# A change to a kernel

A Trainium2 kernel in Tile. Each change is traced through the code before it is run; then its result is given, and at the end why.

## The kernel

This version passes the check below.

~~~python
from contextlib import ExitStack
import concourse.bass as bass
import concourse.tile as tile
from concourse import mybir
from concourse._compat import with_exitstack
from concourse.masks import make_identity
F32 = mybir.dt.float32
AF = mybir.ActivationFunctionType
ALU = mybir.AluOpType
AX = mybir.AxisListType
PSUM = bass.MemoryType.PSUM
DRAM = bass.MemoryType.DRAM
P = 128
EPS = 1e-5
SLOPE = 0.01
BIG = 1e16
FMAX = 3.4028234663852886e38
@with_exitstack
def kernel_body(
    ctx: ExitStack,
    tc: tile.TileContext,
    x: bass.AP,
    adj: bass.AP,
    w0: bass.AP,
    b0: bass.AP,
    src_proj: bass.AP,
    trg_proj: bass.AP,
    wks: bass.AP,
    wqs: bass.AP,
    wvs: bass.AP,
    wo: bass.AP,
    out: bass.AP,
):
    nc = tc.nc
    N, DM = x.shape
    H, D = src_proj.shape[1:]
    HD = H * D
    NB = N // P
    KC = DM // P
    HC = HD // P
    HG = H // 2
    GW = HG * D
    RPT = P // H
    assert DM == 512 and HD == 512 and N % 2048 == 0
    const = ctx.enter_context(tc.tile_pool(name="const", bufs=1))
    dram = ctx.enter_context(tc.tile_pool(name="dram", bufs=1, space=DRAM))
    ident = const.tile([P, P], F32, name="ident")
    make_identity(nc, ident)
    eps = const.tile([P, 1], F32, name="eps")
    nc.gpsimd.memset(eps, EPS)
    d1_d = dram.tile([P, NB, HD], F32, name="d1_d")
    trg_d = dram.tile([NB * H, P], F32, name="trg_d")
    x1_d = dram.tile([N, DM], F32, name="x1_d")
    q_d = dram.tile([P, HC, N], F32, name="q_d")
    def normed(pool, xt):
        stats = pool.tile([P, 6], F32, name="stats")
        nc.vector.bn_stats(stats, xt)
        mv = pool.tile([P, 2], F32, name="mv")
        nc.vector.bn_aggr(mv, stats)
        rstd = pool.tile([P, 1], F32, name="rstd")
        nc.scalar.activation(rstd, mv[:, 1:2], AF.Sqrt, bias=eps)
        nc.vector.reciprocal(rstd, rstd)
        hn = pool.tile([P, DM], F32, name="hn")
        nc.vector.tensor_scalar(hn, xt, mv[:, 0:1], rstd, ALU.subtract, ALU.mult)
        return hn
    l0 = ExitStack()
    keep = l0.enter_context(tc.tile_pool(name="l0keep", bufs=1))
    src = keep.tile([P, NB, H], F32, name="src")
    with tc.tile_pool(name="p0c", bufs=1) as pc, tc.tile_pool(name="p0", bufs=3) as pw, tc.tile_pool(
        name="p0t", bufs=3, space=PSUM
    ) as pst, tc.tile_pool(name="p0m", bufs=3, space=PSUM) as psm:
        wn = pc.tile([P, HC, DM], F32, name="wn")
        nc.sync.dma_start(wn, w0.rearrange("(c p) i -> p c i", p=P))
        bb = pc.tile([P, HD], F32, name="bb")
        nc.sync.dma_start(bb, b0.partition_broadcast(P))
        proj = pc.tile([P, 2, HD], F32, name="proj")
        nc.sync.dma_start(proj[:, 0, :], src_proj.rearrange("x h d -> (x h d)").partition_broadcast(P))
        nc.sync.dma_start(proj[:, 1, :], trg_proj.rearrange("x h d -> (x h d)").partition_broadcast(P))
        trg = pc.tile([P, NB, H], F32, name="trg")
        wt = pc.tile([P, KC, HD], F32, name="wt")
        for kc in range(KC):
            tp = pst.tile([P, 512], F32, tag="tp", name="wtp")
            for c in range(HC):
                nc.tensor.transpose(tp[:, bass.ts(c, P)], wn[:, c, bass.ts(kc, P)], ident)
            nc.vector.tensor_copy(wt[:, kc, :], tp)
        for rb in range(NB):
            xt = pw.tile([P, DM], F32, name="xt")
            nc.sync.dma_start(xt, x[bass.ts(rb, P), :])
            hn = normed(pw, xt)
            tp = pst.tile([P, 512], F32, tag="tp", name="htp")
            for kc in range(KC):
                nc.tensor.transpose(tp[:, bass.ts(kc, P)], hn[:, bass.ts(kc, P)], ident)
            hT = pw.tile([P, DM], F32, name="hT")
            nc.scalar.activation(hT, tp, AF.Relu)
            mp = psm.tile([P, HD], F32, name="mp")
            for kc in range(KC):
                nc.tensor.matmul(
                    mp, lhsT=hT[:, bass.ts(kc, P)], rhs=wt[:, kc, :],
                    start=(kc == 0), stop=(kc == KC - 1),
                )
            d1 = pw.tile([P, HD], F32, name="d1")
            nc.vector.tensor_add(d1, mp, bb)
            nc.sync.dma_start(d1_d[:, rb, :], d1)
            pr = pw.tile([P, 2, HD], F32, name="pr")
            for s in range(2):
                nc.gpsimd.tensor_mul(pr[:, s, :], d1, proj[:, s, :])
            for s, dst in ((0, src), (1, trg)):
                nc.vector.tensor_reduce(
                    dst[:, rb, :], pr[:, s, :].rearrange("p (h d) -> p h d", d=D), AX.X, ALU.add
                )
        trg_rows = trg.rearrange("p rb h -> p (rb h)")
        for k in range(NB // RPT):
            tp = pst.tile([P, 512], F32, tag="tp", name="ttp")
            nc.tensor.transpose(tp[:, :P], trg_rows[:, bass.ts(k, P)], ident)
            tt = pw.tile([P, P], F32, name="tt")
            nc.vector.tensor_copy(tt, tp[:, :P])
            nc.sync.dma_start(trg_d[bass.ts(k, P), :], tt)
    HALF = N // 2
    with tc.tile_pool(name="a0k", bufs=1) as pk, tc.tile_pool(name="a0a", bufs=4) as pa, tc.tile_pool(
        name="a0t", bufs=5
    ) as pt, tc.tile_pool(name="a0p", bufs=3) as pp, tc.tile_pool(name="a0s", bufs=3) as psb, tc.tile_pool(
        name="a0tr", bufs=3, space=PSUM
    ) as ptr, tc.tile_pool(name="a0o", bufs=2, space=PSUM) as po:
        def scores0(trg_b, adj_rows, src_col):
            ts_, nm2, sm2 = [], psb.tile([P, 2], F32, name="nm2"), psb.tile([P, 2], F32, name="sm2")
            for f in range(2):
                t = pt.tile([P, HALF], F32, name="t")
                nc.scalar.activation(t, trg_b[:, bass.ts(f, HALF)], AF.Identity, bias=src_col)
                nc.vector.scalar_tensor_tensor(t, t, SLOPE, t, ALU.mult, ALU.max)
                nc.vector.tensor_tensor_reduce(
                    out=t, in0=t, in1=adj_rows[f], scale=-1.0, scalar=FMAX,
                    op0=ALU.add, op1=ALU.min, accum_out=nm2[:, f : f + 1],
                )
                ts_.append(t)
            nm = psb.tile([P, 1], F32, name="nm")
            nc.vector.tensor_reduce(nm, nm2, AX.X, ALU.min)
            for f in range(2):
                nc.scalar.activation(
                    ts_[f], ts_[f], AF.Exp, bias=nm, scale=-1.0, accum_out=sm2[:, f : f + 1]
                )
            return ts_, sm2
        def gather0(g, rb, hh, xt, v, ts_, sm2):
            o = po.tile([P, D], F32, name="o")
            nq = N // 1024
            for q in range(nq):
                tr = ptr.tile([P, 1024], F32, name="tr")
                per = nq // 2
                for j in range(8):
                    nc.tensor.transpose(
                        tr[:, bass.ts(j, P)],
                        ts_[q // per][:, bass.ds((q % per) * 1024 + j * P, P)], ident,
                    )
                pT = pp.tile([P, 1024], F32, name="pT")
                if q % 4 == 3:
                    nc.vector.tensor_copy(pT, tr)
                else:
                    nc.scalar.copy(pT, tr)
                for j in range(8):
                    mb = q * 8 + j
                    nc.tensor.matmul(
                        o, lhsT=pT[:, bass.ts(j, P)], rhs=v[:, mb, bass.ts(hh, D)],
                        start=(mb == 0), stop=(mb == NB - 1),
                    )
            den = psb.tile([P, 1], F32, name="den")
            nc.vector.tensor_reduce(den, sm2, AX.X, ALU.add)
            nc.vector.reciprocal(den, den)
            cols = xt[:, bass.ts(hh, D)]
            nc.vector.scalar_tensor_tensor(cols, o, den, cols, ALU.mult, ALU.add)
            if hh == HG - 1:
                nc.sync.dma_start(x1_d[bass.ts(rb, P), bass.ts(g, GW)], xt)
        pending = None
        for g in range(2):
            trg_b = []
            v = pk.tile([P, NB, GW], F32, name="v")
            for hh in range(HG):
                tb = pk.tile([P, N], F32, tag=f"tb{hh}", name=f"tb{hh}")
                nc.sync.dma_start(
                    tb.rearrange("p (rb n) -> p rb n", n=P),
                    trg_d.rearrange("(rb h) n -> h rb n", h=H)[g * HG + hh].partition_broadcast(P),
                )
                trg_b.append(tb)
            nc.sync.dma_start(v, d1_d[:, :, bass.ts(g, GW)])
            for rb in range(NB):
                halves = []
                for f in range(2):
                    a = pa.tile([P, HALF], F32, name="a")
                    nc.sync.dma_start(a, adj[bass.ts(rb, P), bass.ts(f, HALF)])
                    halves.append(a)
                xt = psb.tile([P, GW], F32, name="xt")
                nc.sync.dma_start(xt, x[bass.ts(rb, P), bass.ts(g, GW)])
                for hh in range(HG):
                    ts_, sm2 = scores0(trg_b[hh], halves, src[:, rb, g * HG + hh : g * HG + hh + 1])
                    if pending is not None:
                        gather0(*pending)
                    pending = (g, rb, hh, xt, v, ts_, sm2)
        gather0(*pending)
    l0.close()
    kv = ctx.enter_context(tc.tile_pool(name="kv", bufs=1))
    kT = kv.tile([P, HC, N], F32, name="kT")
    vv = kv.tile([P, NB, HD], F32, name="vv")
    with tc.tile_pool(name="p2c", bufs=1) as pc, tc.tile_pool(name="p2", bufs=2) as pw, tc.tile_pool(
        name="p2b", bufs=2
    ) as pb, tc.tile_pool(name="p2t", bufs=3, space=PSUM) as pst, tc.tile_pool(
        name="p2m", bufs=4, space=PSUM
    ) as psm:
        ws = []
        for nm_, w in (("wk", wks), ("wq", wqs), ("wv", wvs)):
            wt = pc.tile([P, KC, HD], F32, name=nm_)
            for h in range(H):
                nc.scalar.dma_start(
                    wt[:, :, bass.ts(h, D)], w[h].rearrange("(kc p) d -> p kc d", p=P)
                )
            ws.append(wt)
        wk, wq, wv = ws
        for nb in range(N // 512):
            hT = pb.tile([P, KC, 512], F32, name="hT")
            for j in range(4):
                rb = nb * 4 + j
                xt = pw.tile([P, DM], F32, name="xt")
                nc.sync.dma_start(xt, x1_d[bass.ts(rb, P), :])
                hn = normed(pw, xt)
                tp = pst.tile([P, KC, P], F32, name="tp")
                for kc in range(KC):
                    nc.tensor.transpose(tp[:, kc, :], hn[:, bass.ts(kc, P)], ident)
                nc.scalar.activation(hT[:, :, bass.ts(j, P)], tp, AF.Relu)
            qs = pb.tile([P, HC, 512], F32, name="qs")
            for c in range(HC):
                for w, kind in ((wk, 0), (wq, 1)):
                    mp = psm.tile([P, 512], F32, tag="mp", name="mp")
                    for kc in range(KC):
                        nc.tensor.matmul(
                            mp, lhsT=w[:, kc, bass.ts(c, P)], rhs=hT[:, kc, :],
                            start=(kc == 0), stop=(kc == KC - 1),
                        )
                    if kind == 0:
                        nc.vector.tensor_copy(kT[:, c, bass.ts(nb, 512)], mp)
                    else:
                        nc.scalar.mul(qs[:, c, :], mp, -1.0 / D**0.5)
            nc.sync.dma_start(q_d[:, :, bass.ts(nb, 512)], qs)
            for j in range(4):
                mp = psm.tile([P, 512], F32, tag="mp", name="mpv")
                for kc in range(KC):
                    nc.tensor.matmul(
                        mp, lhsT=hT[:, kc, bass.ts(j, P)], rhs=wv[:, kc, :],
                        start=(kc == 0), stop=(kc == KC - 1),
                    )
                nc.vector.tensor_copy(vv[:, nb * 4 + j, :], mp)
    CH = 1024
    NCH = N // CH
    with tc.tile_pool(name="a1k", bufs=1) as pk, tc.tile_pool(name="a1a", bufs=NCH + 1) as pa, tc.tile_pool(
        name="a1t", bufs=2 * NCH
    ) as pt, tc.tile_pool(name="a1p", bufs=3) as pp, tc.tile_pool(name="a1q", bufs=2) as pq, tc.tile_pool(
        name="a1x", bufs=1
    ) as px, tc.tile_pool(name="a1s", bufs=3) as psb, tc.tile_pool(
        name="a1sc", bufs=2, space=PSUM
    ) as psc, tc.tile_pool(name="a1tr", bufs=2, space=PSUM) as ptr, tc.tile_pool(
        name="a1o", bufs=2, space=PSUM
    ) as po:
        wot = pk.tile([P, HC, DM], F32, name="wot")
        nc.scalar.dma_start(wot, wo.rearrange("h d o -> (h d) o").rearrange("(c p) o -> p c o", p=P))
        def penalties(rb):
            pen = []
            for c in range(NCH):
                a = pa.tile([P, CH], F32, name="a")
                nc.sync.dma_start(a, adj[bass.ts(rb, P), bass.ts(c, CH)])
                if rb * P // CH == c:
                    diag = a[:, bass.ds(rb * P - c * CH, P)]
                    nc.vector.tensor_max(diag, diag, ident)
                nc.vector.tensor_scalar_max(a, a, 0.0)
                nc.gpsimd.tensor_scalar(a, a, -1.0, -BIG, ALU.add, ALU.mult)
                pen.append(a)
            return pen
        def scores1(qT, pen, h):
            c0, r0 = h // 2, (h % 2) * D
            ts_ = []
            nm4 = psb.tile([P, NCH], F32, name="nm4")
            sm4 = psb.tile([P, NCH], F32, name="sm4")
            for c in range(NCH):
                sc = psc.tile([P, CH], F32, name="sc")
                for j in range(CH // 512):
                    nc.tensor.matmul(
                        sc[:, bass.ts(j, 512)],
                        lhsT=qT[r0 : r0 + D, c0, :],
                        rhs=kT[r0 : r0 + D, c0, bass.ds(c * CH + j * 512, 512)],
                        start=True, stop=True,
                    )
                t = pt.tile([P, CH], F32, name="t")
                nc.vector.tensor_tensor_reduce(
                    out=t, in0=sc, in1=pen[c], scale=1.0, scalar=FMAX,
                    op0=ALU.add, op1=ALU.min, accum_out=nm4[:, c : c + 1],
                )
                ts_.append(t)
            nm = psb.tile([P, 1], F32, name="nm")
            nc.vector.tensor_reduce(nm, nm4, AX.X, ALU.min)
            for c in range(NCH):
                nc.scalar.activation(
                    ts_[c], ts_[c], AF.Exp, bias=nm, scale=-1.0, accum_out=sm4[:, c : c + 1]
                )
            return ts_, sm4
        def gather1(att, h, ts_, sm4):
            o = po.tile([P, 512], F32, tag="o", name="o")
            for q in range(N // 512):
                tr = ptr.tile([P, 512], F32, tag="tr", name="tr")
                for j in range(4):
                    nc.tensor.transpose(
                        tr[:, bass.ts(j, P)], ts_[q // 2][:, bass.ds((q % 2) * 512 + j * P, P)], ident
                    )
                pT = pp.tile([P, 512], F32, name="pT")
                if q % 2:
                    nc.vector.tensor_copy(pT, tr)
                else:
                    nc.scalar.copy(pT, tr)
                for j in range(4):
                    mb = q * 4 + j
                    nc.tensor.matmul(
                        o[:, :D], lhsT=pT[:, bass.ts(j, P)], rhs=vv[:, mb, bass.ts(h, D)],
                        start=(mb == 0), stop=(mb == NB - 1),
                    )
            den = psb.tile([P, 1], F32, name="den")
            nc.vector.tensor_reduce(den, sm4, AX.X, ALU.add)
            nc.vector.reciprocal(den, den)
            nc.vector.tensor_scalar_mul(att[:, bass.ts(h, D)], o[:, :D], den)
        def project(rb, att):
            xt = px.tile([P, DM], F32, name="xt")
            nc.sync.dma_start(xt, x1_d[bass.ts(rb, P), :])
            tr = ptr.tile([P, 512], F32, tag="tr", name="atr")
            for c in range(HC):
                nc.tensor.transpose(tr[:, bass.ts(c, P)], att[:, bass.ts(c, P)], ident)
            aT = px.tile([P, HD], F32, name="aT")
            nc.scalar.copy(aT, tr)
            o = po.tile([P, 512], F32, tag="o", name="oo")
            for c in range(HC):
                nc.tensor.matmul(
                    o, lhsT=aT[:, bass.ts(c, P)], rhs=wot[:, c, :], start=(c == 0), stop=(c == HC - 1)
                )
            nc.vector.tensor_add(xt, xt, o)
            nc.sync.dma_start(out[bass.ts(rb, P), :], xt)
        pending = done = None
        for rb in range(NB):
            qT = pq.tile([P, HC, P], F32, name="qT")
            nc.sync.dma_start(qT, q_d[:, :, bass.ts(rb, P)])
            pen = penalties(rb)
            att = pq.tile([P, HD], F32, name="att")
            for h in range(H):
                ts_, sm4 = scores1(qT, pen, h)
                if pending is not None:
                    gather1(*pending[1:])
                    if done is not None:
                        project(*done)
                        done = None
                    if h == 0:
                        done = pending[:2]
                pending = (rb, att, h, ts_, sm4)
        gather1(*pending[1:])
        if done is not None:
            project(*done)
        project(*pending[:2])
_INS = [
    "x", "adj", "L0_gnn_W", "L0_gnn_b", "L0_gnn_src_proj", "L0_gnn_trg_proj",
    "L1_gnn_Wks", "L1_gnn_Wqs", "L1_gnn_Wvs", "L1_gnn_Wo",
]
def kernel(**inputs):
    import numpy as _np
    import concourse.bacc as _bacc
    import concourse.tile as _tile
    from concourse import mybir as _mybir
    from concourse.bass_utils import run_bass_kernel_spmd as _run
    nc = _bacc.Bacc("TRN2", target_bir_lowering=False, num_devices=1)
    arrays, args = {}, []
    for name in _INS:
        a = _np.ascontiguousarray(inputs[name])
        arrays[f"in_{name}_dram"] = a
        args.append(nc.dram_tensor(f"in_{name}_dram", a.shape, _mybir.dt.from_np(a.dtype), kind="ExternalInput").ap())
    shape = tuple(inputs["x"].shape)
    args.append(nc.dram_tensor("out_0_dram", shape, F32, kind="ExternalOutput").ap())
    with _tile.TileContext(nc) as tc:
        kernel_body(tc, *args)
    r = _run(nc, [arrays], core_ids=[0])
    return r.results[0]["out_0_dram"]
~~~

## The check

Each version is built for the chip and then run in the instruction-level simulator with its race detector on. The run must end, and the outputs must be finite and agree with the reference within bounds. A version can fail by a data race, a semaphore race, a deadlock, NaN or inf, wrong values, a read of memory that it has not written, or a refusal by the build. The simulator fills memory that was never written with NaN and refuses most reads of bytes that still belong to an earlier tile. Tile gives a tile its slot at its first write; tiles of one tag take their slots in the order in which the code first writes them, while other ready work may be reordered; a deadlock over slots is found when the kernel is built. The race detector takes semaphore waits and drains, with what follows from them, as order. Queue order serves between TensorE's matmuls and transposes, except in the row-tile case below; on another engine it does not order a compute instruction's write after an earlier compute instruction's read, whatever the distance. It also counts as data races, when nothing orders them, two engines on one PSUM bank and 32-partition quadrant, reads included; two matmuls from different row tiles of one tiling mode into one bank and quadrant; and two Pool instructions in which different Q7 cores both read or both write the same 16 partitions, the cores being counted from each operand's start partition. A wait on an engine's compute instruction covers its earlier compute instructions. Most reads of SBUF or PSUM bytes last written under another tensor's name are refused, padding included.

## Change 1, to the kernel above

~~~diff
--- before.py
+++ after.py
@@ -195,9 +195,9 @@
                     pending = (g, rb, hh, xt, v, ts_, sm2)
         gather0(*pending)
     l0.close()
-    kv = ctx.enter_context(tc.tile_pool(name="kv", bufs=1))
-    kT = kv.tile([P, HC, N], F32, name="kT")
-    vv = kv.tile([P, NB, HD], F32, name="vv")
+    k_d = dram.tile([P, HC, N], F32, name="k_d")
+    v_d = dram.tile([P, NB, HD], F32, name="v_d")
+    att_d = dram.tile([N, HD], F32, name="att_d")
     with tc.tile_pool(name="p2c", bufs=1) as pc, tc.tile_pool(name="p2", bufs=2) as pw, tc.tile_pool(
         name="p2b", bufs=2
     ) as pb, tc.tile_pool(name="p2t", bufs=3, space=PSUM) as pst, tc.tile_pool(
@@ -224,6 +224,7 @@
                     nc.tensor.transpose(tp[:, kc, :], hn[:, bass.ts(kc, P)], ident)
                 nc.scalar.activation(hT[:, :, bass.ts(j, P)], tp, AF.Relu)
             qs = pb.tile([P, HC, 512], F32, name="qs")
+            ks = pb.tile([P, HC, 512], F32, name="ks")
             for c in range(HC):
                 for w, kind in ((wk, 0), (wq, 1)):
                     mp = psm.tile([P, 512], F32, tag="mp", name="mp")
@@ -233,10 +234,12 @@
                             start=(kc == 0), stop=(kc == KC - 1),
                         )
                     if kind == 0:
-                        nc.vector.tensor_copy(kT[:, c, bass.ts(nb, 512)], mp)
+                        nc.vector.tensor_copy(ks[:, c, :], mp)
                     else:
                         nc.scalar.mul(qs[:, c, :], mp, -1.0 / D**0.5)
             nc.sync.dma_start(q_d[:, :, bass.ts(nb, 512)], qs)
+            nc.sync.dma_start(k_d[:, :, bass.ts(nb, 512)], ks)
+            vs = pb.tile([P, 4, HD], F32, name="vs")
             for j in range(4):
                 mp = psm.tile([P, 512], F32, tag="mp", name="mpv")
                 for kc in range(KC):
@@ -244,117 +247,220 @@
                         mp, lhsT=hT[:, kc, bass.ts(j, P)], rhs=wv[:, kc, :],
                         start=(kc == 0), stop=(kc == KC - 1),
                     )
-                nc.vector.tensor_copy(vv[:, nb * 4 + j, :], mp)
+                nc.vector.tensor_copy(vs[:, j, :], mp)
+            nc.sync.dma_start(v_d[:, bass.ts(nb, 4), :], vs)
     CH = 1024
     NCH = N // CH
-    with tc.tile_pool(name="a1k", bufs=1) as pk, tc.tile_pool(name="a1a", bufs=NCH + 1) as pa, tc.tile_pool(
-        name="a1t", bufs=2 * NCH
-    ) as pt, tc.tile_pool(name="a1p", bufs=3) as pp, tc.tile_pool(name="a1q", bufs=2) as pq, tc.tile_pool(
-        name="a1x", bufs=1
-    ) as px, tc.tile_pool(name="a1s", bufs=3) as psb, tc.tile_pool(
-        name="a1sc", bufs=2, space=PSUM
-    ) as psc, tc.tile_pool(name="a1tr", bufs=2, space=PSUM) as ptr, tc.tile_pool(
-        name="a1o", bufs=2, space=PSUM
+    GR = 2
+    NG = NB // GR
+    STEPS = GR * NCH
+    MB = NB // STEPS
+    LEAD = STEPS + 1
+    PR = 2 * D
+    with tc.tile_pool(name="a1w", bufs=1) as pk, tc.tile_pool(name="a1kv", bufs=NCH) as pkv, tc.tile_pool(
+        name="a1a", bufs=9
+    ) as pa, tc.tile_pool(name="a1t", bufs=24) as pt, tc.tile_pool(name="a1p", bufs=7) as pp, tc.tile_pool(
+        name="a1q", bufs=3
+    ) as pq, tc.tile_pool(name="a1x", bufs=1) as px, tc.tile_pool(name="a1s", bufs=12) as psb, tc.tile_pool(
+        name="a1sc", bufs=3, space=PSUM
+    ) as psc, tc.tile_pool(name="a1tr", bufs=4, space=PSUM) as ptr, tc.tile_pool(
+        name="a1o", bufs=1, space=PSUM
     ) as po:
         wot = pk.tile([P, HC, DM], F32, name="wot")
         nc.scalar.dma_start(wot, wo.rearrange("h d o -> (h d) o").rearrange("(c p) o -> p c o", p=P))
-        def penalties(rb):
-            pen = []
-            for c in range(NCH):
-                a = pa.tile([P, CH], F32, name="a")
-                nc.sync.dma_start(a, adj[bass.ts(rb, P), bass.ts(c, CH)])
-                if rb * P // CH == c:
-                    diag = a[:, bass.ds(rb * P - c * CH, P)]
-                    nc.vector.tensor_max(diag, diag, ident)
-                nc.vector.tensor_scalar_max(a, a, 0.0)
-                nc.gpsimd.tensor_scalar(a, a, -1.0, -BIG, ALU.add, ALU.mult)
-                pen.append(a)
-            return pen
-        def scores1(qT, pen, h):
-            c0, r0 = h // 2, (h % 2) * D
-            ts_ = []
-            nm4 = psb.tile([P, NCH], F32, name="nm4")
-            sm4 = psb.tile([P, NCH], F32, name="sm4")
-            for c in range(NCH):
-                sc = psc.tile([P, CH], F32, name="sc")
-                for j in range(CH // 512):
+        class Group:
+            def __init__(self, c, g):
+                self.c, self.g = c, g
+                self.t = {}
+                self.nm = {}
+                self.sm = {}
+                self.pT = {}
+        kv = {c: ([], []) for c in range(HC)}
+        def load_keys(c, q):
+            k = pkv.tile([P, CH], F32, name="kc")
+            nc.sync.dma_start(k, k_d[:, c, bass.ts(q, CH)])
+            kv[c][0].append(k)
+        def load_values(c, q):
+            v = pkv.tile([P, CH // P, PR], F32, name="vc")
+            nc.sync.dma_start(v, v_d[:, bass.ts(q, CH // P), bass.ts(c, PR)])
+            kv[c][1].append(v)
+        def load_queries(G):
+            G.q = pq.tile([P, GR * P], F32, name="q")
+            nc.sync.dma_start(G.q, q_d[:, G.c, bass.ts(G.g, GR * P)])
+        def penalty(G, r, q):
+            rb = G.g * GR + r
+            a = pa.tile([P, CH], F32, name="a")
+            nc.sync.dma_start(a, adj[bass.ts(rb, P), bass.ts(q, CH)])
+            if rb * P // CH == q:
+                diag = a[:, bass.ds(rb * P - q * CH, P)]
+                nc.gpsimd.tensor_scalar(diag, diag, 0.0, None, ALU.max)
+                nc.vector.tensor_max(diag, diag, ident)
+            nc.gpsimd.tensor_scalar(a, a, 0.0, -1.0, ALU.max, ALU.add)
+            nc.gpsimd.tensor_scalar(a, a, -BIG, None, ALU.mult)
+            return a
+        def scores(G, r, q, half):
+            if half == 0:
+                G.t[r, q] = [pt.tile([P, CH], F32, name="t") for _ in range(2)]
+                if q == 0:
+                    G.nm[r] = [psb.tile([P, 2 * NCH], F32, name="nm8") for _ in range(2)]
+            ks = kv[G.c][0]
+            sc = [psc.tile([P, 512], F32, name="sc") for _ in range(2)]
+            for h in range(2):
+                nc.tensor.matmul(
+                    sc[h],
+                    lhsT=G.q[h * D : (h + 1) * D, bass.ts(r, P)],
+                    rhs=ks[q][h * D : (h + 1) * D, bass.ts(half, 512)],
+                    start=True, stop=True,
+                )
+            return sc
+        def masked(G, r, q, half, sc, a):
+            for h in range(2):
+                cols = bass.ts(half, 512)
+                nc.vector.tensor_tensor_reduce(
+                    out=G.t[r, q][h][:, cols], in0=sc[h], in1=a[:, cols], scale=1.0, scalar=FMAX,
+                    op0=ALU.add, op1=ALU.min, accum_out=G.nm[r][h][:, 2 * q + half : 2 * q + half + 1],
+                )
+        def smallest(G, r):
+            for h in range(2):
+                nm = psb.tile([P, 1], F32, name="nm")
+                nc.vector.tensor_reduce(nm, G.nm[r][h], AX.X, ALU.min)
+                G.nm[r, h] = nm
+                G.sm[r, h] = psb.tile([P, NCH], F32, name="sm4")
+        def exps(G, r, q):
+            for h in range(2):
+                t = G.t[r, q][h]
+                nc.scalar.activation(
+                    t, t, AF.Exp, bias=G.nm[r, h], scale=-1.0, accum_out=G.sm[r, h][:, q : q + 1]
+                )
+        def turned(G, i):
+            trs = []
+            for b in range(MB):
+                mb = i * MB + b
+                q, at = mb * P // CH, mb * P % CH
+                tr = ptr.tile([P, 512], F32, tag="tr", name="tr")
+                for h in range(2):
+                    for r in range(GR):
+                        nc.tensor.transpose(
+                            tr[:, bass.ts(h * GR + r, P)], G.t[r, q][h][:, bass.ds(at, P)], ident
+                        )
+                trs.append(tr)
+            return trs
+        def taken(G, i, trs, b):
+            pT = pp.tile([P, 512], F32, name="pT")
+            if b == MB - 1:
+                nc.vector.tensor_copy(pT, trs[b])
+            else:
+                nc.scalar.copy(pT, trs[b])
+            G.pT[i, b] = pT
+        def weighted(G, i):
+            vs = kv[G.c][1]
+            if i == 0:
+                G.o = po.tile([P, GR * P], F32, name="o")
+            for b in range(MB):
+                mb = i * MB + b
+                q, at = mb * P // CH, mb % (CH // P)
+                pT = G.pT.pop((i, b))
+                for h in range(2):
                     nc.tensor.matmul(
-                        sc[:, bass.ts(j, 512)],
-                        lhsT=qT[r0 : r0 + D, c0, :],
-                        rhs=kT[r0 : r0 + D, c0, bass.ds(c * CH + j * 512, 512)],
-                        start=True, stop=True,
-                    )
-                t = pt.tile([P, CH], F32, name="t")
-                nc.vector.tensor_tensor_reduce(
-                    out=t, in0=sc, in1=pen[c], scale=1.0, scalar=FMAX,
-                    op0=ALU.add, op1=ALU.min, accum_out=nm4[:, c : c + 1],
-                )
-                ts_.append(t)
-            nm = psb.tile([P, 1], F32, name="nm")
-            nc.vector.tensor_reduce(nm, nm4, AX.X, ALU.min)
-            for c in range(NCH):
-                nc.scalar.activation(
-                    ts_[c], ts_[c], AF.Exp, bias=nm, scale=-1.0, accum_out=sm4[:, c : c + 1]
-                )
-            return ts_, sm4
-        def gather1(att, h, ts_, sm4):
-            o = po.tile([P, 512], F32, tag="o", name="o")
-            for q in range(N // 512):
-                tr = ptr.tile([P, 512], F32, tag="tr", name="tr")
-                for j in range(4):
-                    nc.tensor.transpose(
-                        tr[:, bass.ts(j, P)], ts_[q // 2][:, bass.ds((q % 2) * 512 + j * P, P)], ident
-                    )
-                pT = pp.tile([P, 512], F32, name="pT")
-                if q % 2:
-                    nc.vector.tensor_copy(pT, tr)
-                else:
-                    nc.scalar.copy(pT, tr)
-                for j in range(4):
-                    mb = q * 4 + j
-                    nc.tensor.matmul(
-                        o[:, :D], lhsT=pT[:, bass.ts(j, P)], rhs=vv[:, mb, bass.ts(h, D)],
+                        G.o[h * D : (h + 1) * D, :],
+                        lhsT=vs[q][:, at, bass.ts(h, D)],
+                        rhs=pT[:, bass.ts(h, GR * P)],
                         start=(mb == 0), stop=(mb == NB - 1),
                     )
-            den = psb.tile([P, 1], F32, name="den")
-            nc.vector.tensor_reduce(den, sm4, AX.X, ALU.add)
+        def finish(G):
+            oT = px.tile([P, GR * P], F32, name="oT")
+            nc.scalar.copy(oT, G.o)
+            den = psb.tile([P, GR, 2], F32, name="den")
+            for r in range(GR):
+                for h in range(2):
+                    nc.vector.tensor_reduce(den[:, r, h : h + 1], G.sm[r, h], AX.X, ALU.add)
             nc.vector.reciprocal(den, den)
-            nc.vector.tensor_scalar_mul(att[:, bass.ts(h, D)], o[:, :D], den)
-        def project(rb, att):
+            back = ptr.tile([P, 512], F32, tag="tr", name="back")
+            for r in range(GR):
+                nc.tensor.transpose(back[:, bass.ts(r, P)], oT[:, bass.ts(r, P)], ident)
+            att = px.tile([P, GR, PR], F32, name="att")
+            for r in range(GR):
+                for h in range(2):
+                    nc.vector.tensor_scalar_mul(
+                        att[:, r, bass.ts(h, D)], back[:, bass.ds(r * P + h * D, D)], den[:, r, h : h + 1]
+                    )
+            nc.sync.dma_start(
+                att_d[bass.ts(G.g, GR * P), bass.ts(G.c, PR)].rearrange("(r p) d -> p r d", p=P), att
+            )
+        def project(rb):
             xt = px.tile([P, DM], F32, name="xt")
             nc.sync.dma_start(xt, x1_d[bass.ts(rb, P), :])
+            at = px.tile([P, HD], F32, name="at")
+            nc.sync.dma_start(at, att_d[bass.ts(rb, P), :])
             tr = ptr.tile([P, 512], F32, tag="tr", name="atr")
             for c in range(HC):
-                nc.tensor.transpose(tr[:, bass.ts(c, P)], att[:, bass.ts(c, P)], ident)
+                nc.tensor.transpose(tr[:, bass.ts(c, P)], at[:, bass.ts(c, P)], ident)
             aT = px.tile([P, HD], F32, name="aT")
             nc.scalar.copy(aT, tr)
-            o = po.tile([P, 512], F32, tag="o", name="oo")
+            o = ptr.tile([P, 512], F32, tag="tr", name="oo")
             for c in range(HC):
                 nc.tensor.matmul(
                     o, lhsT=aT[:, bass.ts(c, P)], rhs=wot[:, c, :], start=(c == 0), stop=(c == HC - 1)
                 )
             nc.vector.tensor_add(xt, xt, o)
             nc.sync.dma_start(out[bass.ts(rb, P), :], xt)
-        pending = done = None
-        for rb in range(NB):
-            qT = pq.tile([P, HC, P], F32, name="qT")
-            nc.sync.dma_start(qT, q_d[:, :, bass.ts(rb, P)])
-            pen = penalties(rb)
-            att = pq.tile([P, HD], F32, name="att")
-            for h in range(H):
-                ts_, sm4 = scores1(qT, pen, h)
-                if pending is not None:
-                    gather1(*pending[1:])
-                    if done is not None:
-                        project(*done)
-                        done = None
-                    if h == 0:
-                        done = pending[:2]
-                pending = (rb, att, h, ts_, sm4)
-        gather1(*pending[1:])
-        if done is not None:
-            project(*done)
-        project(*pending[:2])
+        groups = [Group(c, g) for c in range(HC) for g in range(NG)]
+        with tc.manual_schedule():
+            pens = {}
+            def prefetch(n):
+                if n < len(groups) * STEPS:
+                    G, k = groups[n // STEPS], n % STEPS
+                    if k == 0:
+                        load_queries(G)
+                    pens[n] = penalty(G, k // NCH, k % NCH)
+            AHEAD = 5
+            for q in range(NCH):
+                load_keys(0, q)
+                load_values(0, q)
+            for n in range(AHEAD):
+                prefetch(n)
+            for s in range(len(groups) * STEPS + LEAD + 1):
+                prefetch(s + AHEAD)
+                c, at = divmod(s + NCH - 1, NG * STEPS)
+                if 0 < c < HC and at < NCH:
+                    load_keys(c, at)
+                c, at = divmod(s - LEAD - 1 + STEPS - 3, NG * STEPS)
+                if 0 < c < HC and at < STEPS and at % 2 == 0:
+                    load_values(c, at // 2)
+                make = s < len(groups) * STEPS
+                if make:
+                    G, k = groups[s // STEPS], s % STEPS
+                    r, q = k // NCH, k % NCH
+                n = s - LEAD
+                turn = 0 <= n < len(groups) * STEPS
+                if turn:
+                    T, i = groups[n // STEPS], n % STEPS
+                    trs = turned(T, i)
+                if make:
+                    sc = scores(G, r, q, 0)
+                if turn:
+                    for b in range(MB):
+                        taken(T, i, trs, b)
+                if make:
+                    masked(G, r, q, 0, sc, pens[s])
+                if n >= 1:
+                    W, w = groups[(n - 1) // STEPS], (n - 1) % STEPS
+                    weighted(W, w)
+                if make:
+                    sc = scores(G, r, q, 1)
+                    masked(G, r, q, 1, sc, pens.pop(s))
+                    if q == NCH - 1:
+                        smallest(G, r)
+                e = s - NCH
+                if 0 <= e < len(groups) * STEPS:
+                    exps(groups[e // STEPS], e % STEPS // NCH, e % STEPS % NCH)
+                if n >= 1 and w == STEPS - 1:
+                    finish(W)
+                    if W.c == HC - 1 and W.g > 0:
+                        for r in range(GR):
+                            project((W.g - 1) * GR + r)
+            for r in range(GR):
+                project((NG - 1) * GR + r)
 _INS = [
     "x", "adj", "L0_gnn_W", "L0_gnn_b", "L0_gnn_src_proj", "L0_gnn_trg_proj",
     "L1_gnn_Wks", "L1_gnn_Wqs", "L1_gnn_Wvs", "L1_gnn_Wo",
~~~

### Trace

1. The diff in order.
 - kT and vv in SBUF become DRAM tiles k_d, v_d; att_d is added.
 - Phase 2 gets `ks` and `vs` in pool p2b (bufs 2), each stored by a sync DMA.
 - New constants: GR=2, STEPS=GR*NCH, MB, LEAD=STEPS+1, PR=128.
 - Pools: a1kv 4 per tag (kc, vc), a1a 9, a1t 24, a1p 7, a1q 3, a1x 1, a1s 12; PSUM a1sc 3, a1tr 4, a1o 1.
 - `penalty` moves the clamp to Pool and splits the affine.
 - Scores, exps, transposes, weighting, finish and project form a pipeline inside `tc.manual_schedule()`.

2. Sizes. D=64 and H=8 follow from the head pairing. N is not printed; N=4096 suits `name="nm8"` with 2*NCH columns and gives NCH=4, NB=32, NG=16, STEPS=8, MB=4, LEAD=9, 64 groups, 512 steps.
SBUF in KiB: wot 8, kc 16, vc 16, a 36, t 96, pT 14, q 3, px 1+1+2+2+2=8, a1s about 1.5, const about 0.5. That is 199 against roughly 208. Phase 2 holds 24+64+about 8. PSUM: 3+4+1=8 banks, since sc and tr are one bank each and o takes a padded bank. It fits.

3. Are keys and values present before use, with a slot free? Keys load at s=128c-3+at. Old chunk `at` was last read at 128c-4+at, and the new one is first read at 128c+at. Values load at s=128c+5+2q; the old chunk's last `weighted` is at 128c+3+2q, the new one's first at 128c+10+2q. Both windows close in written order.

4. Penalties: iteration s writes pens[s+5] while pens[s] lives, six of nine slots. Queries load at 8G-5 and end at 8G+7, two of three. Arithmetic: max(a,0)-1, then times -BIG, equals the old form; on the diagonal the max with ident comes between the clamps. Tile orders the Pool/Vector/Pool chain, and all operands are SBUF.

5. t tiles. Step 8G+k writes two at `masked` half 0. `turned` at n reads chunk i//2 of both r, so chunk q is last read at 8G+2q+10. At s=8G+j the previous group still holds 8,8,6,6,4,4,2,2 steps and the current one j+1: the maximum is 10 steps, 20 tiles of 24. `turned` precedes `masked` in the iteration.
Would fixed rotation break this? Step 3 is freed at 16 but rotation would want it at 15. Slots come from a free pool of released tiles, where four remain free.

6. Is each t complete when read? Exps of step e run at e+4; `smallest` for r=0 is at 8G+3 and the first exp at 8G+4. The first transposes at 8G+9 need step 8G+4, exponentiated at 8G+8. Chunk 3 is turned at 8G+15 and its last exp is at 8G+11. nm8's eight columns are all written by `2 * q + half` before the min; sm4's four by q. sm4 tiles live until finish at 8G+17, at most eight of twelve.

7. pT has bufs=7. At s=9, `taken` writes four. At s=10 it writes four more before `weighted(W, w)` of n=0 in the text. The eighth, by `nc.vector.tensor_copy(pT, trs[b])`, needs a slot held until a matmul written later. Does this cycle?
PE order at s=10 is turned, scores(0), weighted(0), scores(1). turned needs tr slots freed by the s=9 copies; scores(0) needs sc freed by `masked` at s=9. weighted(0) needs the four pT of s=9 only. None waits for the eighth copy. So PE frees a slot, the Vector copy proceeds, and `masked` follows. The later scores(1) needs sc: three slots, two held by half 0, one free and the other after `masked`, which runs after that copy. No cycle exists between engine queues. ACT writes b=0..2 into the three free slots, no wait.
A middle trip repeats this. Were `manual_schedule` to place all engines in one global order, the build would stop here; its definition is not printed.

8. PSUM hazards. The two score matmuls use row tiles 0 and 64, each into its own sc bank; a bank passes from one row tile to the other only after the Vector read. `weighted` has K=128 and writes partitions 0-63 or 64-127: column tiles in different quadrants. The Trainium skill's PSUM page makes a `first_mm` clear cover only the bank's written quadrants, so `start=(mb == 0)` for h=1 leaves h=0's sum intact. The output is 256 fp32, within a bank.
The four tr tiles go to ACT and Vector in different banks. back, atr and oo reuse tr after `taken`; at most four are needed. G.o with one slot is read by `finish` at w=7, before the next group's w=0 an iteration later.

9. Index check. tr columns (h*2+r)*128 match `rhs=pT[:, bass.ts(h, GR * P)]` as (r,n). `vs[q][:, at, ...]` with at = mb%8 names the local block. back at r*128+h*64 matches the oT rows. den[r,h] sums sm[r,h]. att_d is written by four c passes; `project` for g-1 runs at c=3 after its last store, DRAM dependencies tracked, and g=15 follows the loop. The last s=521 gives n-1=511, so all work drains. `n >= 1 and w` short-circuits while w is unset. Only written columns of back are read.

10. Weighing. No race, stale read or wrong index appears. The riskiest access is the eighth pT write; it closes on PE's queue, where `weighted(W, w)` waits for nothing that follows that copy. The remaining risk is a build deadlock there under a stricter order. The forecast is a pass.

Verdict before the run: it passes the check (chance of passing: 66 in 100).

### Result

The version passed the check.

## Why change 1 passed

A near version deadlocked:

~~~text
DeadlockException: Deadlock detected!
Tile kc_34383 (needed by I-34384, InstDMACopy from kernel.py::283) is waiting for a slot of tag 'kc' (without tag= or offset=, a tile's tag is its name) of pool 'a1kv' (bufs=5); all of that tag's slots are held by kc_27206, kc_27208, kc_27210, kc_27212, kc_34381.
Tile sc_34450 (needed by I-34452, InstMatmult from kernel.py::314) is waiting for a slot of tag 'sc' (without tag= or offset=, a tile's tag is its name) of pool 'a1sc' (bufs=3); all of that tag's slots are held by sc_34427, sc_34428, sc_34449.
If the tiles on a line above must be live at the same time, raise bufs= for their tag or give some of them another tag.
[cut]
~~~

From that version to this one:

~~~diff
--- before.py
+++ after.py
@@ -258,5 +258,5 @@
     LEAD = STEPS + 1
     PR = 2 * D
-    with tc.tile_pool(name="a1w", bufs=1) as pk, tc.tile_pool(name="a1kv", bufs=NCH + 1) as pkv, tc.tile_pool(
+    with tc.tile_pool(name="a1w", bufs=1) as pk, tc.tile_pool(name="a1kv", bufs=NCH) as pkv, tc.tile_pool(
         name="a1a", bufs=9
     ) as pa, tc.tile_pool(name="a1t", bufs=24) as pt, tc.tile_pool(name="a1p", bufs=7) as pp, tc.tile_pool(
@@ -276,19 +276,14 @@
                 self.sm = {}
                 self.pT = {}
-        kv = {}
-        def load_pair(c):
-            ks, vs = [], []
-            for q in range(NCH):
-                k = pkv.tile([P, CH], F32, name="kc")
-                nc.sync.dma_start(k, k_d[:, c, bass.ts(q, CH)])
-                ks.append(k)
-            for q in range(NCH):
-                v = pkv.tile([P, CH // P, PR], F32, name="vc")
-                nc.sync.dma_start(v, v_d[:, bass.ts(q, CH // P), bass.ts(c, PR)])
-                vs.append(v)
-            kv[c] = ks, vs
-        def load_group(G):
-            if G.g == 0:
-                load_pair(G.c)
+        kv = {c: ([], []) for c in range(HC)}
+        def load_keys(c, q):
+            k = pkv.tile([P, CH], F32, name="kc")
+            nc.sync.dma_start(k, k_d[:, c, bass.ts(q, CH)])
+            kv[c][0].append(k)
+        def load_values(c, q):
+            v = pkv.tile([P, CH // P, PR], F32, name="vc")
+            nc.sync.dma_start(v, v_d[:, bass.ts(q, CH // P), bass.ts(c, PR)])
+            kv[c][1].append(v)
+        def load_queries(G):
             G.q = pq.tile([P, GR * P], F32, name="q")
             nc.sync.dma_start(G.q, q_d[:, G.c, bass.ts(G.g, GR * P)])
@@ -417,11 +412,20 @@
                     G, k = groups[n // STEPS], n % STEPS
                     if k == 0:
-                        load_group(G)
+                        load_queries(G)
                     pens[n] = penalty(G, k // NCH, k % NCH)
             AHEAD = 5
+            for q in range(NCH):
+                load_keys(0, q)
+                load_values(0, q)
             for n in range(AHEAD):
                 prefetch(n)
             for s in range(len(groups) * STEPS + LEAD + 1):
                 prefetch(s + AHEAD)
+                c, at = divmod(s + NCH - 1, NG * STEPS)
+                if 0 < c < HC and at < NCH:
+                    load_keys(c, at)
+                c, at = divmod(s - LEAD - 1 + STEPS - 3, NG * STEPS)
+                if 0 < c < HC and at < STEPS and at % 2 == 0:
+                    load_values(c, at // 2)
                 make = s < len(groups) * STEPS
                 if make:
~~~

The easiest break is the handover of `kc` and `vc` between head pairs. Taking N=4096 (the near message's `bufs=5` for `NCH + 1` agrees), `load_keys(c, at)` runs at s=128c-3+at. `scores` last reads the old chunk at 128c-4+at, one iteration earlier. `load_values(c, at // 2)` for chunk q runs at 128c+5+2q, after the old chunk's last `weighted` at 128c+3+2q. Each load therefore waits only on matmuls already written.

The near version called `load_pair` from `prefetch` at s=128c-5. Its first key tile, kc_34381, took the fifth slot. The second, kc_34383, needed old chunk 0, whose last reader stands at 128c-4. The same `prefetch` then issues the adjacency load of step 128c on the same sync queue. That block is diagonal (rb=0, q=0), so likely `nc.vector.tensor_max(diag, diag, ident)` waited on Vector ahead of `masked`. That left sc_34427 and sc_34428 unread, and I-34452, the second half's second score matmul of that iteration, could not get sc_34450. TensorE never reached 128c-4. The message names the two tile waits; the link through sync and Vector comes from the code, since the rest is cut.

The deciding rule comes from the code and the message: under this written order, a load that reuses a slot must follow the slot's last reader when work ahead of that reader needs what queues behind the load.

On a chip. No chip run of this version is shown, and a pass in the simulator leaves that open.

The trace in hindsight. The forecast was right. Step 3 decided it: its load and last-read iterations for keys and values recount exactly. Step 3 did not follow what queues behind a blocked load, namely the adjacency DMA and the diagonal `tensor_max`; the near version shows that this was the sharper risk than the eighth `pT` write of step 10. The pass settles step 7's open doubt about how `manual_schedule` orders the engines, as far as the build goes. Step 2 assumed N=4096, which is not printed; `bufs=5` for `NCH + 1` supports it. Step 5 rested on slots coming from a free pool rather than by rotation, and the build found no deadlock there.

To carry over. When loads are prefetched into reused slots under a hand-written order, compare each load's iteration with the last read of the tile it replaces. Then follow what queues behind that load, down to rare branches such as the diagonal block.
